# A change to a kernel

A Trainium2 kernel in raw Bass. Each change is traced through the code before it is run; then its result is given, and at the end why.

## The kernel

This version passes the check below. Parts that the changes do not touch are left out, as marked.

~~~python
from contextlib import ExitStack
import numpy as np
import concourse.bass as bass
from concourse import mybir
ALU = mybir.AluOpType
ACT = mybir.ActivationFunctionType
AX_X = mybir.AxisListType.X
F32 = mybir.dt.float32
BF16 = mybir.dt.bfloat16
I32 = mybir.dt.int32
P = 128
D = 128
MUL = 32
NA = 9
ROW_TILES = 16
HALF_TILES = 8
QUAD_TILES = 4
# ... lines 18 to 22 left out
BANK = 512
# ... lines 24 to 27 left out
GROUP = 8
# ... lines 29 to 31 left out
RING = 14
HALVES = 2
STAGED = 4
# ... lines 35 to 41 left out
MERGED = 4
QUADS = P // MERGED
TURNS = 3
X_QUADS = [c for c in range(QUADS) if c % GROUP in FETCHED[c // GROUP % 2]]
FILLED = 20
# ... lines 47 to 54 stand in the diff
C_COEF = C_IDENT + P
C_IOTA = C_COEF + 4 * NA
C_TURN = C_IOTA + WIN0
C_SWAP = C_TURN + P
C_SWAP2 = C_SWAP + P
# ... lines 60 to 77 left out
def constants(n_nodes):
# ... lines 79 to 95 left out
    row = np.where(lane % 2 == 0, lane // 2, P - 1 - lane // 2)
# ... lines 97 to 115 left out
def gnn_kernel(nc, x, src, dst, attr, weight, w_lin, w_tp, consts, out, tables, x1):
    g = Shared()
    g.N = x.shape[0]
    g.E = src.shape[0]
    g.RN = g.E // ROW_EDGES
    g.TN = g.E // P
    g.SRC_PASSES = -(-g.N // WIN0)
    g.PASSES1 = g.N // WIN + 1
    g.NB = g.N // (BATCH * P)
    assert g.RN == P and 2 <= g.NB <= 16 and g.NB % 2 == 0
    assert g.E == P * ROW_EDGES and g.N % 1024 == 0 and g.N <= 2 ** SRC_BITS
    with ExitStack() as ctx:
        def sb(name, shape, dt):
            return ctx.enter_context(nc.sbuf_tensor(name, shape, dt))
        g.turn = ctx.enter_context(nc.semaphore("turn"))
# ... lines 131 to 137 stand in the diff
        g.n_pass = sb("n_pass", [P, 3], I32)
        g.w_t = sb("w_t", [P, D], F32)
        g.mix = sb("mix", [P, NA, D], F32)
        g.tile_start = sb("tile_start", [P, g.TN], F32)
# ... lines 142 to 151 stand in the diff
            g.keys = sm("keys", [P, ROW_EDGES], F32)
            g.w_row = sm("w_row", [P, ROW_EDGES], F32)
            g.on = sm("on", [P, 2], F32)
            g.pair = sm("pair", [P, 5], F32)
            g.node_f = sm("node_f", [P, 3, QUADS], F32)
            setup(nc, g, src, dst, weight, w_lin, w_tp, consts)
            first_edges(nc, g, x, tables[0])
        norm_stage(nc, g, "norm0", x, x1, g.w_t[:])
        layer1(nc, g, x1, attr, out)
def link_farthest(nc, link, a, b, far, reach, miss, limit):
    link(nc.vector.scalar_tensor_tensor(out=far, in0=a, scalar=-limit / 2.0, in1=b, op0=ALU.add, op1=ALU.subtract))
# ... lines 163 to 168 left out
def setup(nc, g, src, dst, weight, w_lin, w_tp, consts):
    RN, TN = g.RN, g.TN
    with ExitStack() as ctx:
        def sb(name, shape, dt):
            return ctx.enter_context(nc.sbuf_tensor(name, shape, dt))
        def sem(name):
            return ctx.enter_context(nc.semaphore(name))
# ... lines 176 to 189 left out
        some = sb("some", [P, 4], F32)
# ... lines 191 to 199 left out
        pt = ctx.enter_context(nc.psum_tensor("pt", [P, 4, 512], F32))
# ... lines 201 to 225 left out
        def _(sp):
# ... lines 227 to 230 left out
            for to, from_scalars, from_vectors in loads:
                sp.dma_start(to[0:MUL, :], from_scalars).then_inc(weights_in, 16)
                for i in range(3):
                    sp.dma_start(to[MUL + i:P:3, :], from_vectors).then_inc(weights_in, 16)
        @block.gpsimd
        def _(pool):
            pool.wait_ge(row_no_made, 1)
            pool.sem_inc(g.turn, 1)
            for k, (to, row) in enumerate(((rows_i[0], src), (rows_i[1], dst), (g.w_row, weight))):
                pool.indirect_dma_start(to[:], None, row.rearrange("(r c) -> r c", r=RN),
                                        bass.IndirectOffsetOnAxis(ap=row_no[:], axis=0)).then_inc(rows_in[k], 16)
        @block.vector
        def _(dve):
            steps = [0]
            def link(ins):
                steps[0] += 1
                ins.then_inc(dve_step, 1)
                dve.wait_ge(dve_step, steps[0])
# ... lines 249 to 317 left out
            link(nc.vector.tensor_scalar(keep_a[:], some[:, 0:1], -1.0, 1.0, ALU.mult, ALU.add))
            nc.vector.tensor_copy(g.pair[:, 1:2], upper[:, 0:1])
            link(nc.vector.tensor_tensor(g.pair[:, 0:1], lower[:, 0:1], keep_a[:], ALU.mult))
            link(nc.vector.tensor_tensor(g.pair[:, 2:3], upper[:, 0:1], lower[:, 1:2], ALU.subtract))
            link(nc.vector.tensor_scalar(g.pair[:, 2:3], g.pair[:, 2:3], 1.0, keep_a[:], ALU.subtract, ALU.mult))
            link(nc.vector.tensor_tensor(g.pair[:, 3:4], lower[:, 1:2], lower[:, 0:1], ALU.subtract))
            link(nc.vector.tensor_scalar(g.pair[:, 3:4], g.pair[:, 3:4], 1.0, None, ALU.add))
            for k, col in enumerate((3, 0, 2)):
                link(nc.vector.tensor_scalar(shown_in[:, k, :], g.cst[:, C_IDENT:C_IDENT + P:MERGED],
                                             g.pair[:, col:col + 1], None, ALU.mult))
# ... lines 328 to 334 stand in the diff
            for c in range(3):
                place = g.cst[:, C_PLACE + c:C_PLACE + c + 1]
                link(nc.vector.tensor_scalar(g.node_f[:, c, :], extents, place, None, ALU.is_le))
                link(nc.vector.tensor_tensor(g.node_f[:, c, :], g.node_f[:, c, :], deltas, ALU.mult))
                link(nc.vector.tensor_tensor(g.node_f[:, c, :], g.node_f[:, c, :], firsts, ALU.add))
                link(nc.vector.tensor_scalar(g.node_f[:, c, :], g.node_f[:, c, :], place, None, ALU.add))
        @block.tensor
        def _(pe):
            ident = g.cst[:, C_IDENT:C_IDENT + P]
            turn = g.cst[:, C_TURN:C_TURN + P]
            pe.wait_ge(consts_in, 32)
            n = 0
            for which, q in col_groups:
# ... lines 348 to 350 left out
                for j in range(4):
                    k = 4 * q + j
                    last = nc.tensor.matmul(pt[:, n % 4, j * P:j * P + RN], rows_f[which][0:RN, k * P:(k + 1) * P],
                                            turn, start=True, stop=True)
                last.then_inc(group_done, 1)
# ... lines 356 to 358 left out
            for q in range(4):
                pe.wait_ge(group_out, n - 3)
                for j in range(4):
                    k = 4 * q + j
                    for part in range(2):
                        first = dst_parts[part][0:RN, k:k + 1].to_broadcast([RN, P])
                        last = nc.tensor.matmul(pt[:, n % 4, j * P:j * P + RN], first, turn_bf[:],
                                                start=(part == 0), stop=(part == 1))
                last.then_inc(group_done, 1)
# ... lines 368 to 381 left out
        def _(act):
            nc.scalar.memzero(g.acc[:]).then_inc(acc_zero, 1)
            cols = [g.src_col, g.dst_col]
            for n in range(n_groups):
# ... lines 386 to 393 left out
                nc.scalar.copy(o, i).then_inc(group_out, 1)
# ... lines 395 to 406 left out
def first_edges(nc, g, x, stage):
    n, RN = ROW_EDGES, g.RN
    R = ROW_TILES
    PS = g.SRC_PASSES
    L = MERGED
    GROUPS = QUADS // GROUP
# ... lines 413 to 416 left out
    COLS = QUADS + TURNS - 1
    OFFS = P + L
    PER = L * GROUPS
    LH = L // HALVES
# ... lines 421 to 432 left out
    with ExitStack() as ctx:
        def sb(name, shape, dt):
            return ctx.enter_context(nc.sbuf_tensor(name, shape, dt))
        def sem(name):
            return ctx.enter_context(nc.semaphore(name))
# ... lines 438 to 457 left out
        some = sb("edge_some", [P, 2], F32)
# ... lines 459 to 469 left out
        feat = sb("l_feat", [P, 2 * RING, D], F32)
        ones, minus = feat[:, 2 * RING - 1, :], feat[:, 2 * RING - 2, 0:P // 2].bitcast(BF16)
        first, last = feat[:, 2 * RING - 3, 0:R], feat[:, 2 * RING - 3, R:2 * R]
        rows_in = [[feat[:, (3 * z + c) * STAGED:(3 * z + c + 1) * STAGED, :] for c in range(3)] for z in range(2)]
        hot_of = [buf[:, i * WIN0:(i + 1) * WIN0] for buf in (g.keys, g.w_row) for i in range(GROUP)]
        place_b = ctx.enter_context(nc.psum_tensor("place_b", [P, 2 * BANK], F32))
        got = ctx.enter_context(nc.psum_tensor("got", [P, 2 * BANK], F32))
# ... lines 477 to 495 left out
        landings_cleared = sem("landings_cleared")
        first_turned = sem("first_turned")
# ... lines 498 to 511 left out
        feat_in = [sem(f"l_feat_in{i}") for i in range(RING)]
# ... lines 513 to 519 left out
        hot_made = sem("l0_hot_made")
        summed = sem("summed")
# ... lines 522 to 532 left out
        def next_group(hf, t, s, j, n, last):
            at = s * GROUPS + j + n
# ... lines 535 to 565 left out
        def _(sp):
# ... lines 567 to 592 left out
        def _(act):
            def split_step(b, i):
                quads = slice(b * STAGED, (b + 1) * STAGED)
# ... lines 596 to 602 left out
                if c < 2:
                    to = x_near[:, quads, 3 * c + part, :]
                else:
                    top = (P, 2 * REST, REST)[part]
                    to, rows = x_rest[0:top, quads, :], rows[0:top]
                nc.scalar.copy(to, rows).then_inc(split, 1)
            for s, (p, k) in enumerate(merges):
# ... lines 610 to 618 left out
                if s == n_short:
                    run_lo, run_hi = by_run(g.w_row)
                    nc.scalar.copy(w_lo, run_lo).then_inc(runs_copied, 1)
                    nc.scalar.copy(w_hi, run_hi).then_inc(w_saved, 1)
                elif whole(s, p, k):
                    both = pairs(w, p, k)
                    nc.scalar.copy(crossed(p, k)[:, :, 0, :], both[:, :, 1, :])
                    nc.scalar.copy(crossed(p, k)[:, :, 1, :], both[:, :, 0, :]).then_inc(w_saved, 1)
                else:
                    nc.scalar.copy(like(w_low, p, k), w_lo).then_inc(w_saved, 1)
# ... lines 629 to 631 left out
                nc.scalar.copy(key_hi, like(higher, p, k)).then_inc(high_moved, 1)
            act.wait_ge(cols_cut, 1)
            nc.scalar.copy(src_f[:], src_i).then_inc(cols_cast, 1)
            act.wait_ge(cols_cut, 2)
            act.wait_ge(w_moved, 2 * len(merges))
            nc.scalar.copy(dst_f, g.keys[:].bitcast(I32)).then_inc(cols_cast, 1)
            def by_lane(tab):
                return tab[:].rearrange("p (s t c) -> p s t c", s=L, t=R)
            for b in range(12):
# ... lines 641 to 647 left out
                nc.scalar.copy(tab[:, :, t:t + 4, 0:QUADS], turned).then_inc(cols_out, 1)
                nc.scalar.copy(tab[:, :, t:t + 4, QUADS:COLS], turned[:, :, :, 0:TURNS - 1]).then_inc(cols_out, 1)
            act.wait_ge(cols_out, 24)
            nc.scalar.memzero(pre[:, 0, :]).then_inc(zeroed, 1)
            def stage_part(wd, h, t, s):
                act.wait_ge(summed, h * GROUPS + (SUMMED0 - GROUPS))
                cols = bass.ds(t * COLS + (wd + s * (R * COLS)), QUADS)
                nc.scalar.copy(id_of[s % 2][:], id_tab[:, cols]).then_inc(staged, 1)
                nc.scalar.copy(src_of[s % 2][:], src_tab[:, cols]).then_inc(staged, 1)
# ... lines 657 to 707 left out
        def _(dve):
# ... lines 709 to 787 left out
            def link(ins):
                steps[0] += 1
                ins.then_inc(step, 1)
                dve.wait_ge(step, steps[0])
# ... lines 792 to 842 left out
            def hots(k, h, s, j):
                dve.wait_ge(staged, h * 3 + 3)
                dve.wait_ge(summed, k + (SUMMED0 - 1))
                for i in range(GROUP):
                    c = j * GROUP + i
                    made = nc.vector.tensor_scalar(hot_of[(j % 2) * GROUP + i], iota[KIND[j % 2][i]], src_of[s % 2][:, c:c + 1],
                                                   w_of[s % 2][:, c:c + 1], ALU.is_equal, ALU.mult)
                made.then_inc(hot_made, 1)
            def add_part(h, t, s, from_pass):
                at = dve.value_load(starts_row[0:1, bass.ds(t * OFFS + (P + s), 1)], min_val=0, max_val=g.N - 1)
                at = (at + from_pass).with_bounds(min_val=0, max_val=g.N - 1)
                dve.wait_ge(summed, h * GROUPS + (GROUPS + SUMMED0))
                dve.wait_ge(added, h + 2)
                to = g.acc[:, bass.ds(at, BANK)]
                nc.vector.tensor_tensor(to, to, pre[:, s % 2, :], ALU.add).then_inc(added, 1)
            with dve.Fori(0, n_turns) as wd:
                with dve.Fori(0, n_src) as ws:
# ... lines 860 to 897 left out
                    nc.vector.tensor_scalar(src_at, src_at, src_jump, None, ALU.add).then_inc(turn_step, 1)
# ... lines 899 to 905 left out
        def _(pool):
            pool.wait_ge(begun, 1)
            pool.sem_inc(landings_cleared, 1)
            for b in range(BATCHES):
                if b >= 2:
                    pool.wait_ge(left_made, 6 * b - 9)
                    pool.sem_inc(g.turn, 1)
                for c in range(3):
                    for i in range(STAGED):
                        quad = X_QUADS[(b * STAGED + i) % len(X_QUADS)]
# ... lines 916 to 921 left out
            pool.sem_inc(g.turn, 1)
            n_turns, n_src = loop_counts(pool)
            with pool.Fori(0, n_turns) as wd:
                with pool.Fori(0, n_src) as ws:
                    with pool.Fori(0, HALVES * R) as u:
                        for s in range(LH):
                            for j in range(GROUPS):
# ... lines 929 to 931 left out
                                pool.wait_ge(summed, k + (SUMMED0 - AHEAD + 1))
                                pool.sem_inc(g.turn, 1)
                                for m, i in enumerate(GATHERS[j % 2]):
# ... lines 935 to 939 left out
                                    ).then_inc(feat_in[landing % RING], 16)
                    pool.wait_ge(summed, (wd * PS + ws) * (R * PER) + (R * PER + SUMMED0))
                    pool.sem_inc(g.turn, 1)
                    for some in (feat_in[0:RING // 2], feat_in[RING // 2:RING]):
                        pool.inc_swdge_sem(some, [R * USES * 16] * len(some), mode="sub")
                    pool.sem_inc(landings_cleared, 1)
            pool.sem_inc(g.turn, 1)
        @block.tensor
        def _(pe):
            ident = g.cst[:, C_IDENT:C_IDENT + P]
            def keep_left(b, i):
                quads = slice(b * STAGED, (b + 1) * STAGED)
                c, part = i % 3, i // 3
                to = lefts[c].rearrange("p (a d) -> p a d", a=STAGED)
# ... lines 954 to 958 left out
                nc.tensor.matmul(to[0:top], minus[0:top, 0:top], high[0:top], start=False, stop=True,
                                 skip_group_check=True).then_inc(left_made, 1)
# ... lines 961 to 965 left out
            for b in range(12):
# ... lines 967 to 972 left out
                if b == 4:
                    pe.wait_ge(cols_made, 1)
                    nc.tensor.transpose(got[0:R, 0:P], first[:], ident).then_inc(first_turned, 1)
# ... lines 976 to 990 left out
            pe.sem_inc(summed, SUMMED0)
            pe.sem_inc(added, 2)
            def spread(k, t, lane_s, j):
                pe.wait_ge(copied, k + 1)
                for m, i in enumerate(FETCHED[j % 2]):
                    v = (j * GROUP + i) * L + lane_s
                    lane = g.ident_bf[:, v:v + 1].to_broadcast([P, P])
                    last = nc.tensor.matmul(place_b[:, m * P:(m + 1) * P], lane, pos[:, bass.ds(t * P, P)], start=True,
                                            stop=True)
                last.then_inc(placed, 1)
            def fetch(k, j):
# ... lines 1002 to 1005 left out
                pe.sem_inc(g.turn, 1)
                for m in range(NF[z]):
                    a = j // 2 * sum(NF) + z * NF[0] + m
                    to = got[:, m * P:(m + 1) * P]
# ... lines 1010 to 1013 left out
                    last = nc.tensor.matmul(to, rest_hot[z][:, m * P:(m + 1) * P], x_rest[:, a, :], start=False,
                                            stop=True)
                last.then_inc(got_made, 1)
            def sums(k, h, hf, t, s, j):
                places = pe_places(t, hf * LH + s, j)
# ... lines 1019 to 1021 left out
                pe.sem_inc(g.turn, 1)
                for i in range(GROUP):
                    if i == 0:
                        pe.wait_ge(hot_made, k + 1)
                    if i in FETCHED[j % 2]:
                        rows = msg[j % 2][:, FETCHED[j % 2].index(i), :]
                    else:
                        landing = gather_no(s, j) + GATHERS[j % 2].index(i)
                        pe.wait_ge(feat_in[landing % RING],
                                   t * (16 * USES // HALVES) + ((hf * R * USES // HALVES + landing // RING) * 16 + 16))
                        rows = feat[:, landing % RING, :]
                    made = nc.tensor.matmul(pre[:, s % 2, bass.ds(places[i], WIN0)], rows, hot_of[(j % 2) * GROUP + i],
                                            start=False, stop=(j == GROUPS - 1 and i == GROUP - 1),
                                            skip_group_check=True)
                made.then_inc(summed, 1)
            def pe_places(t, s, j):
                cols = bass.ds(t * OFFS + (s * QUADS + j * GROUP), GROUP)
                return nc.values_load_multi_w_load_instructions(
                    starts_row[0:1, cols], engines=[mybir.EngineType.PE], min_val=0, max_val=BANK - WIN0,
                    skip_runtime_bounds_check_because="the starts are set to zero where one lies past the last one that fits")[1]
# ... lines 1042 to 1044 left out
            pe.sem_inc(g.turn, 1)
            with pe.Fori(0, n_turns) as wd:
                with pe.Fori(0, n_src) as ws:
                    w = wd * PS + ws
                    pe.wait_ge(landings_cleared, w + 1)
# ... lines 1050 to 1067 left out
def norm_stage(nc, g, name, x_in, x_out, weights):
    NB = g.N // (BATCH * P)
    assert NB % SLOTS == 0 and NB > SLOTS
    with ExitStack() as ctx:
        def sb(n, shape, dt):
            return ctx.enter_context(nc.sbuf_tensor(f"{name}_{n}", shape, dt))
        def sem(n):
            return ctx.enter_context(nc.semaphore(f"{name}_{n}"))
# ... lines 1076 to 1082 left out
        shift = [sb(f"shift{i}", [P, BATCH], F32) for i in range(2)]
# ... lines 1084 to 1099 left out
        def _(sp):
            sp.sem_inc(free, SLOTS)
            with sp.Fori(0, NB // SLOTS) as i:
                for s in range(SLOTS):
                    b = i * SLOTS + s
                    sp.wait_ge(free, b + 1)
                    sp.dma_start(x_t[s][:], tiles(x_in)[bass.ds(b, 1)].squeeze(0)).then_inc(loaded[s], 16)
        @block.gpsimd
        def _(pool):
# ... lines 1109 to 1113 left out
        def _(pe):
            ident = g.cst[:, C_IDENT:C_IDENT + P]
            for b in range(NB):
                pe.wait_ge(free, b + (SLOTS - 1))
                nodes = g.acc[:, b * (BATCH * P):(b + 1) * (BATCH * P)].rearrange("f (p a) -> f a p", a=BATCH)
                for a in range(BATCH):
                    to = y[:, b % 2, a * P:(a + 1) * P]
                    if weights is not None:
                        last = nc.tensor.matmul(to, nodes[:, a, :], weights, start=True, stop=True)
                    else:
                        last = nc.tensor.transpose(to, nodes[:, a, :], ident)
                last.then_inc(y_made, 1)
        @block.scalar
        def _(act):
# ... lines 1128 to 1130 left out
            def norm(b, s):
                act.wait_ge(shift_made, b + 1)
                for a in range(BATCH):
                    last = nc.scalar.activation(z[s][:, a, :], z[s][:, a, :], ACT.Identity,
                                                bias=shift[s % 2][:, a:a + 1], scale=rstd[s % 2][:, a:a + 1])
                last.then_inc(normed, 1)
            def store(b, s):
                act.wait_ge(normed, b + 1)
                act.dma_start(tiles(x_out)[bass.ds(b, 1)].squeeze(0), z[s][:]).then_inc(stored[s], 16)
# ... lines 1140 to 1157 left out
        def _(dve):
            def measure(i, s, first):
# ... lines 1160 to 1164 left out
                nc.vector.tensor_tensor(z[s][:], x_t[s][:], y[:, s % 2, :].rearrange("p (a d) -> p a d", a=BATCH),
                                        ALU.add).then_inc(free, 1)
# ... lines 1167 to 1172 left out
                dve.sem_inc(g.turn, 1)
# ... lines 1174 to 1176 left out
                nc.vector.tensor_scalar(var[s % 2][:], mv[s % 2][:, :, 1], EPS, None, ALU.add).then_inc(var_made, 1)
            def scale(b, s, first):
# ... lines 1179 to 1183 left out
                nc.vector.scalar_tensor_tensor(shift[s % 2][:], mv[s % 2][:, :, 0], -1.0, rstd[s % 2][:],
                                               ALU.mult, ALU.mult).then_inc(shift_made, 1)
            for s in range(SLOTS):
                measure(0, s, True)
                if s >= 1:
                    scale(s - 1, s - 1, s < 3)
            with dve.Fori(1, NB // SLOTS) as i:
                for s in range(SLOTS):
# ... lines 1192 to 1202 stand in the diff
    with ExitStack() as ctx:
        def sb(name, shape, dt):
            return ctx.enter_context(nc.sbuf_tensor(name, shape, dt))
        def sem(name):
# ... lines 1207 to 1215 stand in the diff
        group = [sb(f"group{z}", [P, NA, GROUP_WIN], F32) for z in range(2)]
        quad = ctx.enter_context(nc.psum_tensor("quad", [P, Q, 512], F32))
        attr_t = ctx.enter_context(nc.psum_tensor("attr_t", [P, 2, 512], F32))
        mixed = ctx.enter_context(nc.psum_tensor("mixed", [P, 512], F32))
        y = ctx.enter_context(nc.psum_tensor("y", [P, BATCH * P], F32))
        x_t = [sb(f"x_t{i}", [P, BATCH, D], F32) for i in range(2)]
        z_t = [sb(f"z_t{i}", [P, BATCH, D], F32) for i in range(2)]
        x_last = sb("x_last", [P, BATCH, D], F32)
        z_last = sb("z_last", [P, BATCH, D], F32)
        stats = sb("stats", [P, BATCH, 6], F32)
        mv = sb("mv", [P, BATCH, 2], F32)
        var, std, rstd, shift = [sb(name, [P, BATCH], F32) for name in ("var", "std", "rstd", "shift")]
        NE = g.NB - 1
        EARLY = RN - g.NB
        zero_made = sem("zero_made")
# ... lines 1231 to 1245 stand in the diff
        x_here = [sem(f"x_here{i}") for i in range(2)]
        x_last_here = sem("x_last_here")
        x_used = sem("x_used")
        y_made = sem("y_made")
# ... lines 1250 to 1264 left out
            return ap.rearrange("(b p a) d -> b p a d", p=P, a=BATCH)
        def batch_of(r):
            return r - EARLY if EARLY <= r < EARLY + NE else None
        def in_slot(w, e):
# ... lines 1269 to 1293 stand in the diff
            for z in range(2):
                sp.wait_ge(attr_here[z], n_loads * (8 * RN) + 16 * (1 - z))
            sp.sem_inc(loads_ended, 1)
# ... lines 1297 to 1321 stand in the diff
        def _(act):
            def normalize(w, e):
                b = w * NE + e
                act.wait_ge(var_made, b + 1)
                nc.scalar.activation(std[:], var[:], ACT.Sqrt).then_inc(std_made, 1)
                act.wait_ge(shift_made, b + 1)
                for a in range(BATCH):
                    done = nc.scalar.activation(z_t[e % 2][:, a, :], z_t[e % 2][:, a, :], ACT.Identity,
                                                bias=shift[:, a:a + 1], scale=rstd[:, a:a + 1])
# ... lines 1331 to 1356 stand in the diff
                for r in range(EARLY, RN):
                    clear_and_copy(r, r % 2, batch_of(r))
            act.wait_ge(last_step, LAST_VAR)
            nc.scalar.activation(std[:], var[:], ACT.Sqrt).then_inc(last_step, 1)
            act.wait_ge(last_step, LAST_SHIFT)
            for a in range(BATCH):
                done = nc.scalar.activation(z_last[:, a, :], z_last[:, a, :], ACT.Identity, bias=shift[:, a:a + 1],
# ... lines 1364 to 1367 left out
            passes_run = act.value_load(g.n_pass[0:1, 1:2], min_val=1, max_val=g.PASSES1)
            for s in range(2):
                act.wait_ge(stored[s], passes_run * ((NE + 1 - s) // 2 * 16) + 16)
            act.sem_inc(g.turn, 1)
# ... lines 1372 to 1378 stand in the diff
            def turn_attr(v, v_half, z):
                pe.wait_ge(attr_here[z], v_half * 16 + 16)
                pe.wait_ge(hot_made, v * 2 + 1)
                pe.sem_inc(g.turn, 1)
                edges = attr_in[z][:].rearrange("t (e m) -> t e m", m=NA)
# ... lines 1384 to 1415 stand in the diff
                            for a in range(BATCH):
                                last = nc.tensor.transpose(y[:, a * P:(a + 1) * P], nodes_of(e)[:, a, :],
                                                           g.cst[:, C_IDENT:C_IDENT + P])
                            last.then_inc(y_made, 1)
                    pe.wait_ge(quad_added, u * 4 + 8)
                    pe.wait_ge(acc_added, u + 2)
# ... lines 1422 to 1435 stand in the diff
            for a in range(BATCH):
                nc.tensor.transpose(quad[:, a, 0:P], nodes_of(NE)[:, a, :], g.cst[:, C_IDENT:C_IDENT + P]
                                    ).then_inc(last_turned, 1)
        @block.vector
        def _(dve):
            def layer1_tables(dve):
                TN, Q, R = g.TN, QUAD_TILES, ROW_TILES
                l1_steps = [0]
                def link(ins):
                    l1_steps[0] += 1
                    ins.then_inc(l1_step, 1)
                    dve.wait_ge(l1_step, l1_steps[0])
                coef = g.cst[:, C_COEF:C_COEF + 4 * NA].rearrange("p (m c) -> p m c", c=4)
                nc.vector.tensor_tensor(g.mix[:, :, 0:MUL], g.w_scalar[:].unsqueeze(1).to_broadcast([P, NA, MUL]),
                                        coef[:, :, 0:1].to_broadcast([P, NA, MUL]), ALU.mult)
                vec = g.mix[:, :, MUL:D].rearrange("p m (w k) -> p m w k", k=3)
                for wv, m0, m1 in ((g.w_vec[0], 0, 4), (g.w_vec[1], 4, NA)):
                    s4 = [P, m1 - m0, MUL, 3]
                    nc.vector.tensor_tensor(vec[:, m0:m1], wv[:].unsqueeze(1).unsqueeze(3).to_broadcast(s4),
                                            coef[:, m0:m1, 1:4].unsqueeze(2).to_broadcast(s4), ALU.mult)
                keep = g.keep[:, 1:2]
                starts = g.tile_start[:]
                by4 = starts.rearrange("p (a b) -> p a b", b=Q)
# ... lines 1459 to 1485 stand in the diff
                dve.wait_ge(hot_made, u * 2 + (h + 3))
                nc.vector.tensor_tensor(hot[:], g.cst[:, C_IOTA:C_IOTA + WIN].unsqueeze(1).to_broadcast(s3),
# ... lines 1488 to 1513 stand in the diff
            def measure(w, e):
                b = w * NE + e
                dve.wait_ge(y_made, b + 1)
                dve.wait_ge(x_here[e % 2], in_slot(w, e) * 16 + 16)
                dve.wait_ge(stored[e % 2], in_slot(w, e) * 16 + 16)
                nc.vector.tensor_tensor(z_t[e % 2][:], x_t[e % 2][:], y[:].rearrange("p (a d) -> p a d", a=BATCH),
                                        ALU.add).then_inc(x_used, 1)
# ... lines 1521 to 1524 left out
                dve.sem_inc(g.turn, 1)
# ... lines 1526 to 1528 left out
                nc.vector.tensor_scalar(var[:], mv[:, :, 1], EPS, None, ALU.add).then_inc(var_made, 1)
# ... lines 1530 to 1533 left out
                nc.vector.scalar_tensor_tensor(shift[:], mv[:, :, 0], -1.0, rstd[:], ALU.mult,
                                               ALU.mult).then_inc(shift_made, 1)
            dve.sem_inc(x_used, 2)
            with passes(dve) as w:
# ... lines 1538 to 1555 stand in the diff
                    row(i, 0)
                    row(i, 1)
                for r in range(EARLY, RN):
                    row(r // 2, r % 2, last=(r == RN - 1))
# ... lines 1560 to 1568 stand in the diff
            dve.wait_ge(x_last_here, 16)
            for a in range(BATCH):
                dve.wait_ge(last_turned, a + 1)
                nc.vector.tensor_tensor(z_last[:, a, :], x_last[:, a, :], quad[:, a, 0:P], ALU.add).then_inc(last_step, 1)
# ... lines 1573 to 1579 left out
            nc.vector.tensor_scalar(var[:], mv[:, :, 1], EPS, None, ALU.add).then_inc(last_step, 1)
# ... lines 1581 to 1583 left out
            nc.vector.scalar_tensor_tensor(shift[:], mv[:, :, 0], -1.0, rstd[:], ALU.mult,
                                           ALU.mult).then_inc(last_step, 1)
_INS = ["x", "src", "dst", "edge_attr_9", "edge_weight", "L0_gnn_W"] + [f"L1_gnn_w{k}" for k in range(5)]
def kernel(**inputs):
# ... lines 1588 to 1598 left out
    x1 = nc.dram_tensor("x1", (n, D), F32, kind="Internal").ap()
# ... lines 1600 to 1602 left out
~~~

## The check

Each version is built for the chip and then run in the instruction-level simulator with its race detector on. The run must end, and the outputs must be finite and agree with the reference within bounds. A version can fail by a data race, a semaphore race, a deadlock, NaN or inf, wrong values, a read of memory that it has not written, or a refusal by the build. The simulator fills memory that was never written with NaN and refuses most reads of bytes that still belong to an earlier tile.

## Change 1, to the kernel above

~~~diff
--- before.py
+++ after.py
@@ -47,8 +47,7 @@
 WIN = 16
 QUAD_WIN = 56
 GROUP_WIN = 192
-TILE_BITS = 6
-QUAD_BITS = 8
+ROW_SLOTS = 2
 BATCH = 4
 SLOTS = 4
 C_IDENT = 0
@@ -131,7 +130,7 @@
         g.cst = sb("cst", [P, C_ALL], F32)
         g.ident_bf = sb("ident_bf", [P, g.RN + 1], BF16)
         g.acc = sb("acc", [P, g.N + BANK], F32)
-        g.src_col = sb("src_col", [P, g.TN + ROW_TILES], F32)
+        g.src_col = sb("src_col", [P, g.TN + ROW_SLOTS * ROW_TILES], F32)
         g.dst_col = sb("dst_col", [P, g.TN], F32)
         g.keep = sb("keep", [P, 2], F32)
         g.jump = sb("jump", [P, 2], F32)
@@ -142,10 +141,7 @@
         g.w_scalar = sb("w_scalar", [P, MUL], F32)
         g.w_vec = [sb(f"w_vec{i}", [P, MUL], F32) for i in range(2)]
         g.dst_rel = g.dst_col
-        g.tile_offs = sb("tile_offs", [P, g.TN // QUAD_TILES], I32)
-        g.quad_offs = sb("quad_offs", [P, g.RN], I32)
         g.row_f = sb("row_f", [P, g.RN], F32)
-        g.row_start = sb("row_start", [P, g.RN], I32)
         with ExitStack() as mid:
             def sm(name, shape, dt):
                 return mid.enter_context(nc.sbuf_tensor(name, shape, dt))
@@ -328,7 +324,7 @@
             dve.sem_inc(pairs_made, 1)
             nc.vector.tensor_scalar(g.pair[:, 4:5], g.pair[:, 0:1], float(CENTER), None, ALU.add)
             dve.wait_ge(group_out, len(col_groups))
-            nc.vector.tensor_copy(g.src_col[:, TN:TN + ROW_TILES], g.src_col[:, 0:ROW_TILES])
+            nc.vector.tensor_copy(g.src_col[:, TN:TN + ROW_SLOTS * ROW_TILES], g.src_col[:, 0:ROW_SLOTS * ROW_TILES])
             dve.wait_ge(weights_in, 16 * 12)
             dve.wait_ge(pairs_shown, 1)
             extents, firsts, deltas = [pb[:, 1, k * QUADS:(k + 1) * QUADS] for k in range(3)]
@@ -1192,11 +1188,6 @@
                     measure(i, s, False)
                     scale(i * SLOTS + (s - 1), (s - 1) % SLOTS, False)
             scale(NB - 1, SLOTS - 1, False)
-def offset_in(word, k, bits, most):
-    if k == 0:
-        return 0
-    low = (word >> (bits * (k - 1))) if k > 1 else word
-    return (low & (2 ** bits - 1)).with_bounds(min_val=0, max_val=most)
 def layer1(nc, g, x1, attr, out):
     RN, TN = g.RN, g.TN
     H, Q, R = HALF_TILES, QUAD_TILES, ROW_TILES
@@ -1207,9 +1198,10 @@
             return ctx.enter_context(nc.semaphore(name))
         zero_bf = sb("zero_bf", [P, NA * QUAD_WIN], BF16)
         off_f = sb("off_f", [P, TN], F32)
-        word_f = sb("word_f", [P, TN // QUAD_TILES], F32)
-        ids = [sb(f"ids{h}", [P, H], I32) for h in range(2)]
-        feat = sb("feat", [P, R, D], F32)
+        tile_offs = sb("tile_offs", [P, TN // Q, Q - 1], I32)
+        row_offs = sb("row_offs", [P, RN + 1, Q], I32)
+        ids = [[sb(f"ids{z}_{h}", [P, H], I32) for h in range(2)] for z in range(ROW_SLOTS)]
+        feat = [sb(f"feat{z}", [P, R, D], F32) for z in range(ROW_SLOTS)]
         attr_in = [sb(f"attr_in{z}", [R, P * NA], F32) for z in range(2)]
         hot = sb("hot", [P, H, WIN], F32)
         attr_hot = [sb(f"attr_hot{h}", [P, H, NA, WIN], F32) for h in range(2)]
@@ -1231,15 +1223,14 @@
         move_step = sem("move_step")
         l1_step = sem("l1_step")
         ids_made = sem("ids_made")
-        feat_in = [sem(f"feat_in{t}") for t in range(R)]
+        feat_in = [[sem(f"feat_in{z}_{q}") for q in range(R // Q)] for z in range(ROW_SLOTS)]
         attr_here = [sem(f"attr_here{z}") for z in range(2)]
-        attr_turned = sem("attr_turned")
-        feat_used = sem("feat_used")
+        first_turned = sem("first_turned")
+        half_summed = sem("half_summed")
         hot_step = sem("hot_step")
         hot_made = sem("hot_made")
         quad_added = sem("quad_added")
         group_zero = sem("group_zero")
-        group_used = sem("group_used")
         acc_added = sem("acc_added")
         loads_ended = sem("loads_ended")
         landings_cleared = sem("feat_cleared")
@@ -1269,25 +1260,33 @@
             return w * ((NE + 1 - e % 2) // 2) + e // 2
         def passes(eng):
             return eng.Fori(0, eng.value_load(g.n_pass[0:1, 1:2], min_val=1, max_val=g.PASSES1))
+        SUMMED = 2 * RN + 1
+        def pass_begun(w):
+            return w * SUMMED + 2 * ROW_SLOTS
+        def all_mixed(w):
+            return pass_begun(w) + SUMMED
+        def summed(w, r, h):
+            return w * SUMMED + r * 2 + (h + 1 + 2 * ROW_SLOTS)
         @block.sync
         def _(sp):
             attr_rows = attr.rearrange("(r t e) m -> r t (e m)", t=R, e=P)
-            def load_attr(v, row, z):
-                sp.wait_ge(attr_turned, v + 1)
+            def load_attr(row, z):
                 sp.dma_start(attr_in[z][:], attr_rows[bass.ds(row, 1)].squeeze(0)).then_inc(attr_here[z], 16)
-            sp.sem_inc(attr_turned, 2)
-            load_attr(0, 0, 0)
+            load_attr(0, 0)
+            sp.wait_ge(first_turned, 1)
             def load_x(w, e):
                 sp.wait_ge(x_used, w * NE + max(e + 1, 2))
                 sp.dma_start(x_t[e % 2][:], batches(x1)[e]).then_inc(x_here[e % 2], 16)
             sp.dma_start(x_last[:], batches(x1)[NE]).then_inc(x_last_here, 16)
             with passes(sp) as w:
                 with sp.Fori(0, EARLY // 2) as i:
-                    load_attr(w * RN + i * 2 + 1, i * 2 + 1, 1)
-                    load_attr(w * RN + i * 2 + 2, i * 2 + 2, 0)
+                    for z in range(2):
+                        sp.wait_ge(half_summed, summed(w, i * 2, z * 2 - 4))
+                        load_attr(i * 2 + (z + 1), 1 - z)
                 load_x(w, 0)
                 for r in range(EARLY, RN):
-                    load_attr(w * RN + r + 1, (r + 1) % RN, (r + 1) % 2)
+                    sp.wait_ge(half_summed, summed(w, r - 2, 0))
+                    load_attr((r + 1) % RN, (r + 1) % 2)
                     if r + 1 - EARLY < NE:
                         load_x(w, r + 1 - EARLY)
             n_loads = sp.value_load(g.n_pass[0:1, 1:2], min_val=1, max_val=g.PASSES1)
@@ -1297,25 +1296,23 @@
         @block.gpsimd
         def _(pool):
             with passes(pool) as w:
-                with pool.Fori(0, RN) as r:
-                    u = w * RN + r
+                with pool.Fori(0, RN // ROW_SLOTS) as i:
+                    for z in range(ROW_SLOTS):
+                        for h in range(2):
+                            pool.wait_ge(ids_made, w * (RN * 2) + i * (2 * ROW_SLOTS) + (z * 2 + h + 1))
+                            pool.wait_ge(half_summed, summed(w, i * ROW_SLOTS, (z - ROW_SLOTS) * 2 + h))
+                            pool.sem_inc(g.turn, 1)
+                            for t in range(h * H, h * H + H):
+                                pool.indirect_dma_start(
+                                    feat[z][:, t, :], None, x1,
+                                    bass.IndirectOffsetOnAxis(ap=ids[z][h][:, t % H:t % H + 1], axis=0),
+                                ).then_inc(feat_in[z][t // Q], 16)
+                for z in range(ROW_SLOTS):
                     for q in range(R // Q):
-                        if q % 2 == 0:
-                            pool.wait_ge(ids_made, u * 2 + (q // 2 + 1))
-                        pool.wait_ge(feat_used, u * R + 4 * q + 4)
-                        pool.sem_inc(g.turn, 1)
-                        for t in range(Q * q, Q * q + Q):
-                            pool.indirect_dma_start(
-                                feat[:, t, :], None, x1,
-                                bass.IndirectOffsetOnAxis(ap=ids[t // H][:, t % H:t % H + 1], axis=0),
-                            ).then_inc(feat_in[t], 16)
-                for t in range(R):
-                    pool.wait_ge(feat_in[t], 16 * RN)
-                pool.wait_ge(feat_used, w * (RN * R) + (RN * R + R))
-                pool.wait_ge(ids_made, w * (RN * 2) + (RN * 2 + 2))
+                        pool.wait_ge(feat_in[z][q], 16 * Q * (RN // ROW_SLOTS))
+                pool.wait_ge(half_summed, all_mixed(w))
                 pool.sem_inc(g.turn, 1)
-                for some in (feat_in[0:H], feat_in[H:R]):
-                    pool.inc_swdge_sem(some, [16 * RN] * H, mode="sub")
+                pool.inc_swdge_sem(sum(feat_in, []), [16 * Q * (RN // ROW_SLOTS)] * (ROW_SLOTS * R // Q), mode="sub")
                 pool.sem_inc(landings_cleared, 1)
             pool.sem_inc(g.turn, 1)
         @block.scalar
@@ -1331,26 +1328,23 @@
                 done.then_inc(normed, 1)
                 act.wait_ge(normed, b + 2)
                 act.dma_start(batches(out)[e], z_t[e % 2][:]).then_inc(stored[e % 2], 16)
-            act.sem_inc(group_used, 2)
             act.sem_inc(normed, 1)
             for s in range(2):
                 act.sem_inc(stored[s], 16)
-            for h in range(2):
-                nc.scalar.copy(ids[h][:], g.src_col[:, h * H:h * H + H]).then_inc(ids_made, 1)
+            for z in range(ROW_SLOTS):
+                for h in range(2):
+                    cols = z * R + h * H
+                    nc.scalar.copy(ids[z][h][:], g.src_col[:, cols:cols + H]).then_inc(ids_made, 1)
             with passes(act) as w:
                 def clear_and_copy(r, z, e=None):
-                    u = w * RN + r
-                    act.wait_ge(group_used, u + 1)
+                    act.wait_ge(half_summed, summed(w, r, -2))
                     nc.scalar.memzero(group[z][:]).then_inc(group_zero, 1)
                     for h in range(2):
-                        for t in range(h * H, h * H + H):
-                            act.wait_ge(feat_in[t], r * 16 + 16)
-                        nc.scalar.copy(ids[h][:], g.src_col[:, bass.ds(r * R + (R + h * H), H)]
+                        act.wait_ge(half_summed, summed(w, r, h))
+                        nc.scalar.copy(ids[z][h][:], g.src_col[:, bass.ds(r * R + (ROW_SLOTS * R + h * H), H)]
                                        ).then_inc(ids_made, 1)
                         if h == 0 and e is not None:
                             normalize(w, e)
-                act.wait_ge(landings_cleared, w + 1)
-                act.sem_inc(g.turn, 1)
                 with act.Fori(0, EARLY // 2) as i:
                     for z in range(2):
                         clear_and_copy(i * 2 + z, z)
@@ -1372,7 +1366,7 @@
             act.wait_ge(last_stored, 16)
         @block.tensor
         def _(pe):
-            pe.sem_inc(feat_used, R)
+            pe.sem_inc(half_summed, 2 * ROW_SLOTS)
             pe.sem_inc(landings_cleared, 1)
             pe.sem_inc(quad_added, R // Q)
             pe.sem_inc(acc_added, 2)
@@ -1384,32 +1378,38 @@
                 for m in range(NA):
                     last = nc.tensor.transpose(attr_t[:, z, m * R:(m + 1) * R], edges[:, :, m],
                                                g.cst[0:R, C_IDENT:C_IDENT + R])
-                last.then_inc(attr_turned, 1)
+                return last
             def nodes_of(b):
                 return g.acc[:, b * (BATCH * P):(b + 1) * (BATCH * P)].rearrange("f (p a) -> f a p", a=BATCH)
-            turn_attr(0, 0, 0)
+            def tile_places(r, h):
+                cols = bass.ds(r * (R - R // Q) + h * (H - H // Q), H - H // Q)
+                places = nc.values_load_multi_w_load_instructions(
+                    tile_offs[0:1].rearrange("p a b -> p (a b)")[:, cols], engines=[mybir.EngineType.PE], min_val=0,
+                    max_val=QUAD_WIN - WIN,
+                    skip_runtime_bounds_check_because="offsets are set to zero where one lies past the window")[1]
+                return [0, *places[0:Q - 1], 0, *places[Q - 1:]]
+            turn_attr(0, 0, 0).then_inc(first_turned, 1)
             pe.wait_ge(zero_made, 1)
             with passes(pe) as w:
-                def row(r, z, v_half, e=None):
+                def row(r, half_r, z, v_half, e=None):
                     u = w * RN + r
                     turn_attr(u + 1, v_half, 1 - z)
-                    for q in range(R // Q):
-                        word = pe.value_load(g.tile_offs[0:1, bass.ds(r * (R // Q) + q, 1)], min_val=0,
-                                             max_val=2 ** (3 * TILE_BITS) - 1)
-                        pe.wait_ge(quad_added, u * 4 + q + 1)
-                        nc.tensor.matmul(quad[:, q, 0:NA * QUAD_WIN], zero_bf[0:1, 0:P], zero_bf[0:1, :],
-                                         start=True, stop=False, skip_group_check=True)
-                        if q % 2 == 0:
-                            pe.wait_ge(hot_made, u * 2 + (q // 2 + 4))
-                        bank = quad[:, q, 0:NA * QUAD_WIN].rearrange("p (m n) -> p m n", m=NA)
-                        for t in range(Q * q, Q * q + Q):
-                            off = offset_in(word, t % Q, TILE_BITS, QUAD_WIN - WIN)
-                            pe.wait_ge(feat_in[t], r * 16 + 16)
-                            nc.tensor.matmul(bank[:, :, bass.ds(off, WIN)], feat[:, t, :],
-                                             attr_hot[t // H][:, t % H, :, :], start=False,
-                                             stop=(t % Q == Q - 1), skip_group_check=True
-                                             ).then_inc(feat_used, 1)
-                        if q == 1 and e is not None:
+                    for h in range(2):
+                        places = tile_places(r, h)
+                        for q in (2 * h, 2 * h + 1):
+                            pe.wait_ge(quad_added, u * 4 + q + 1)
+                            nc.tensor.matmul(quad[:, q, 0:NA * QUAD_WIN], zero_bf[0:1, 0:P], zero_bf[0:1, :],
+                                             start=True, stop=False, skip_group_check=True)
+                            if q % 2 == 0:
+                                pe.wait_ge(hot_made, u * 2 + (h + 4))
+                            bank = quad[:, q, 0:NA * QUAD_WIN].rearrange("p (m n) -> p m n", m=NA)
+                            pe.wait_ge(feat_in[z][q], half_r * (16 * Q) + 16 * Q)
+                            for t in range(Q * q, Q * q + Q):
+                                last = nc.tensor.matmul(bank[:, :, bass.ds(places[t % H], WIN)], feat[z][:, t, :],
+                                                        attr_hot[h][:, t % H, :, :], start=False,
+                                                        stop=(t % Q == Q - 1), skip_group_check=True)
+                        last.then_inc(half_summed, 1)
+                        if h == 0 and e is not None:
                             pe.wait_ge(acc_added, u + 2)
                             pe.wait_ge(x_used, w * NE + e + 2)
                             pe.sem_inc(g.turn, 1)
@@ -1422,14 +1422,15 @@
                     for m in range(NA):
                         last = nc.tensor.matmul(mixed[:, 0:GROUP_WIN], g.mix[:, m, :], group[z][:, m, :],
                                                 start=(m == 0), stop=(m == NA - 1))
-                    last.then_inc(group_used, 1)
+                    return last
                 pe.wait_ge(landings_cleared, w + 1)
                 pe.sem_inc(g.turn, 1)
                 with pe.Fori(0, EARLY // 2) as i:
                     for z in range(2):
-                        row(i * 2 + z, z, w * (RN // 2) + i + z)
+                        row(i * 2 + z, i, z, w * (RN // 2) + i + z)
                 for r in range(EARLY, RN):
-                    row(r, r % 2, w * (RN // 2) + (r // 2 + r % 2), batch_of(r))
+                    last_mixed = row(r, r // 2, r % 2, w * (RN // 2) + (r // 2 + r % 2), batch_of(r))
+                last_mixed.then_inc(half_summed, 1)
             passes_run = pe.value_load(g.n_pass[0:1, 1:2], min_val=1, max_val=g.PASSES1)
             pe.wait_ge(acc_added, passes_run * RN + 2)
             pe.sem_inc(g.turn, 1)
@@ -1459,27 +1460,21 @@
                 off4 = off_f[:].rearrange("p (a b) -> p a b", b=Q)
                 quad_first = starts.rearrange("p (a b c) -> p a b c", b=R // Q, c=Q)[:, :, :, 0]
                 offq = off_f[:, 0:TN // Q].rearrange("p (a b) -> p a b", b=R // Q)
-                def pack(offs, words, bits, out):
-                    shift = float(2 ** bits)
-                    link(nc.vector.scalar_tensor_tensor(words, offs[:, :, 3], shift, offs[:, :, 2], ALU.mult, ALU.add))
-                    link(nc.vector.scalar_tensor_tensor(words, words, shift, offs[:, :, 1], ALU.mult, ALU.add))
-                    link(nc.vector.tensor_scalar(out, words, keep, None, ALU.mult))
-                assert 2 ** TILE_BITS > QUAD_WIN - WIN and 2 ** QUAD_BITS > GROUP_WIN - QUAD_WIN
-                assert 3 * QUAD_BITS <= 24
                 link(nc.vector.tensor_tensor(off4[:, :, 1:Q], by4[:, :, 1:Q],
                                              by4[:, :, 0:1].to_broadcast([P, TN // Q, Q - 1]), ALU.subtract))
-                pack(off4, word_f[:], TILE_BITS, g.tile_offs[:])
+                nc.vector.memset(row_offs[:], 0)
+                link(nc.vector.tensor_scalar(tile_offs[:], off4[:, :, 1:Q], keep, None, ALU.mult))
                 link(nc.vector.tensor_tensor(offq, quad_first, quad_first[:, :, 0:1].to_broadcast([P, RN, R // Q]),
                                              ALU.subtract))
-                pack(offq, word_f[:, 0:RN], QUAD_BITS, g.quad_offs[:])
+                link(nc.vector.tensor_scalar(row_offs[:, 0:RN, 1:Q], offq[:, :, 1:Q], keep, None, ALU.mult))
                 link(nc.vector.tensor_scalar(off_f[:], starts, keep, None, ALU.mult))
                 nc.vector.tensor_tensor(g.dst_rel[:], g.dst_col[:], off_f[:], ALU.subtract)
                 link(nc.vector.tensor_copy(g.row_f[:], off_f[:].rearrange("p (a b) -> p a b", b=R)[:, :, 0]))
-                link(nc.vector.tensor_copy(g.row_start[:], g.row_f[:]))
+                link(nc.vector.tensor_copy(row_offs[:, 1:RN + 1, 0], g.row_f[:]))
             layer1_tables(dve)
             nc.vector.memset(zero_bf[:], 0.0).then_inc(zero_made, 1)
             dve.sem_inc(hot_made, 3)
-            def hots(u, r, h, z):
+            def hots(u, r, h, z, ready):
                 cols = bass.ds(r * R + h * H, H)
                 s3, s4 = [P, H, WIN], [P, H, NA, WIN]
                 by_tile = attr_t[:, z, 0:NA * R].rearrange("p (m t) -> p t m", m=NA)
@@ -1488,26 +1483,28 @@
                                         g.dst_rel[:, cols].unsqueeze(2).to_broadcast(s3),
                                         ALU.is_equal).then_inc(hot_step, 1)
                 dve.wait_ge(hot_step, u * 2 + (h + 1))
-                dve.wait_ge(attr_turned, u + 3)
-                dve.wait_ge(feat_used, u * R + (h * H + H))
+                dve.wait_ge(half_summed, ready)
                 nc.vector.tensor_tensor(attr_hot[h][:], hot[:].unsqueeze(2).to_broadcast(s4),
                                         by_tile[:, h * H:h * H + H, :].unsqueeze(3).to_broadcast(s4),
                                         ALU.mult).then_inc(hot_made, 1)
-            def add_quads(u, r, z, h):
-                word = dve.value_load(g.quad_offs[0:1, bass.ds(r, 1)], min_val=0, max_val=2 ** (3 * QUAD_BITS) - 1)
+            def row_places(r):
+                start, *quads = nc.values_load_multi_w_load_instructions(
+                    row_offs[0:1].rearrange("p a b -> p (a b)")[:, bass.ds(r * Q, Q)],
+                    engines=[mybir.EngineType.DVE], min_val=0, max_val=g.N,
+                    skip_runtime_bounds_check_because="offsets are set to zero where one lies past the window")[1]
+                return start, [0] + [off.with_bounds(min_val=0, max_val=GROUP_WIN - QUAD_WIN) for off in quads]
+            def add_quads(w, r, z, h, offs):
+                u = w * RN + r
+                dve.wait_ge(half_summed, summed(w, r, h))
                 for q in range(2 * h, 2 * h + 2):
-                    off = offset_in(word, q, QUAD_BITS, GROUP_WIN - QUAD_WIN)
                     if q:
                         dve.wait_ge(quad_added, u * 4 + (q + 4))
                     else:
                         dve.wait_ge(group_zero, u + 1)
-                    dve.wait_ge(feat_used, u * R + (R + 4 * q + 4))
-                    to = group[z][:, :, bass.ds(off, QUAD_WIN)]
+                    to = group[z][:, :, bass.ds(offs[q], QUAD_WIN)]
                     nc.vector.tensor_tensor(to, to, quad[:, q, 0:NA * QUAD_WIN].rearrange("p (m n) -> p m n", m=NA),
                                             ALU.add).then_inc(quad_added, 1)
-            def add_row(u, r, z):
-                at = dve.value_load(g.row_start[0:1, bass.ds(r, 1)], min_val=0, max_val=g.N)
-                dve.wait_ge(group_used, u + 3)
+            def add_row(u, at):
                 dve.wait_ge(acc_added, u + 2)
                 to = g.acc[:, bass.ds(at, GROUP_WIN)]
                 nc.vector.tensor_tensor(to, to, mixed[:, 0:GROUP_WIN], ALU.add).then_inc(acc_added, 1)
@@ -1538,18 +1535,20 @@
                 def row(i, z, first=False, last=False):
                     r = i * 2 + z
                     u = w * RN + r
-                    add_quads(u, r, z, 0)
+                    start_before, offs = row_places(r)
+                    add_quads(w, r, z, 0, offs)
                     if not first:
-                        add_row(u - 1, r - 1, 1 - z)
+                        add_row(u - 1, start_before)
                     if not last:
-                        hots(u + 1, r + 1, 0, 1 - z)
+                        hots(u + 1, r + 1, 0, 1 - z, summed(w, r, 0))
                     if isinstance(r, int) and batch_of(r) is not None:
                         measure(w, batch_of(r))
-                    add_quads(u, r, z, 1)
+                    add_quads(w, r, z, 1, offs)
                     if not last:
-                        hots(u + 1, r + 1, 1, 1 - z)
-                hots(w * RN, 0, 0, 0)
-                hots(w * RN, 0, 1, 0)
+                        hots(u + 1, r + 1, 1, 1 - z, summed(w, r, 1))
+                dve.wait_ge(first_turned, 1)
+                hots(w * RN, 0, 0, 0, pass_begun(w))
+                hots(w * RN, 0, 1, 0, pass_begun(w))
                 row(0, 0, first=True)
                 row(0, 1)
                 with dve.Fori(1, EARLY // 2) as i:
@@ -1560,9 +1559,11 @@
                 jump = g.jump[:, 1:2]
                 nc.vector.tensor_scalar(g.dst_rel[:], g.dst_rel[:], jump, None, ALU.subtract).then_inc(move_step, 1)
                 nc.vector.tensor_scalar(g.row_f[:], g.row_f[:], jump, None, ALU.add).then_inc(move_step, 1)
-                add_row(w * RN + RN - 1, RN - 1, 1)
+                last_start = dve.value_load(row_offs[0:1, RN, 0:1], min_val=0, max_val=g.N)
+                dve.wait_ge(half_summed, all_mixed(w))
+                add_row(w * RN + RN - 1, last_start)
                 dve.wait_ge(move_step, w * 3 + 2)
-                nc.vector.tensor_copy(g.row_start[:], g.row_f[:]).then_inc(move_step, 1)
+                nc.vector.tensor_copy(row_offs[:, 1:RN + 1, 0], g.row_f[:]).then_inc(move_step, 1)
                 dve.wait_ge(move_step, w * 3 + 3)
                 dve.wait_ge(normed, w * NE + (NE + 1))
                 dve.sem_inc(g.turn, 1)
~~~

### Trace

1. Hunks in order.
- Constants: `TILE_BITS`, `QUAD_BITS` go and `ROW_SLOTS = 2` comes.
- `g.src_col` grows from TN+16 to TN+32 columns. `g.tile_offs`, `g.quad_offs`, `g.row_start` leave the outer scope. The setup copy now fills 32 tail columns.
- `offset_in` goes. `layer1` gains `tile_offs` [P,512,3] and `row_offs` [P,129,4], plus two slots of `ids` and `feat`; `word_f` goes.
- Semaphores: `feat_in` becomes 2x4. `attr_turned`, `feat_used`, `group_used` give way to `first_turned` and `half_summed`.
- SP, Pool, ACT and DVE waits are rewritten on `summed(w, r, h)`. PE and DVE load unpacked offsets through multi-register loads.

2. Counts, with RN=128. PE gives 4 first, then one per half row, then one for `last_mixed`: 257 a pass. Half h of row r brings the count to 257w+4+2r+h+1, which equals `summed(w,r,h)`. The end of pass w is 257w+261, which equals `all_mixed(w)` and `pass_begun(w+1)`. All increments come from PE, and matmuls complete in program order by the Trainium skill's tensor engine page. No other engine can fill a count.

3. Attribute loads. For i=0, z=0 in pass 0 the wait is 1, and slot 1 is unused. For z=1 the wait is 3, already met by the initial 4. Does that overwrite row 0 in slot 0 unread? `sp.wait_ge(first_turned, 1)` comes before it and closes this. At i=5 the waits are 21 and 23, the first halves of rows 8 and 9, whose turns read rows 9 and 10 from those slots. In pass 1, i=0, z=1 waits 260; row 127's turn of row 0 is covered at 259. Unrolled rows wait for `summed(w, r - 2, 0)`, after the turn of row r-1. The load of row r+1 needs only row r-2, so SP and PE form no cycle. The final count stays 64x16=1024 a pass, plus 16 for slot 0.

4. Ids. ACT makes 4 copies first (rows 0 and 1), then row r writes ids for row r+2. Pool at row p, half h needs 256w+2p+h+1. Row 0 needs 1 and row 2 needs 5, the first loop copy. Row 0 of pass 1 needs 257, the copy at r=126, h=0, which reads columns 2048 to 2055. The last copy ends at column 2079, the last of TN+32. The tail comes from setup after `dve.wait_ge(group_out, len(col_groups))`, which counts every column group.

5. Can ACT overwrite ids while a gather reads them? It waits for `summed(w,r,h)`. Those matmuls waited on both `feat_in[z][q]` of that half, so all eight gathers had landed. The removed direct waits are covered.

6. Landings. Each `feat_in[z][q]` gets 4x16=64 a row, and PE waits for `half_r*64+64`. Could another row's gather fill the 64? Pool's wait works out to 257w+2p+h+1, which is `summed(w, p-2, h)` within the pass, so the next use of a slot is issued only after PE has passed that wait. Only the full sum is used, as the DMA page requires. At p=3, h=1 the wait is 8, row 1's second half. After 64 uses the value is 4096. Pool waits for all eight, then `all_mixed(w)`, then subtracts 4096 from eight names. PE alone else waits on them and is then held by `landings_cleared`. The Trainium skill does not say what the largest subtrahend is.

7. Group buffers. ACT clears for row r at `summed(w,r,-2)`, the first half of row r-1. The mix of row r-2 was issued before that half. At w=1, r=0 the wait is 260, row 127's second half, after row 126's mix. At r=1 it is 262, after `last_mixed`. DVE still waits on `group_zero`, so the clear comes before the add.

8. DVE. `add_quads(..., 0)` waits for row r's first half, which follows the mix of r-1 on PE, so `add_row(u - 1, start_before)` reads a finished `mixed`. PE overwrites `mixed` only at `acc_added >= u+2`. The last row waits for `all_mixed(w)`. Each quad q has its own 2 KiB bank, and PE's `quad_added` wait of 4u+q+1 is kept, so DVE reading banks 0 and 1 does not meet PE in 2 and 3.

9. Hots. `hots(u+1, h)` waits for `summed(w,r,h)`. That covers the last read of `attr_hot[h]` and the turn of row u+1 at the head of row u. Row 0 uses `first_turned` and `pass_begun(w)`. PE's next turn into a bank waits for `hot_made` v*2+1, both halves of row v-2. No bank conflict opens.

10. Is there a cycle in the late rows? PE signals half 0 before waiting for `acc_added, u + 2`. From PE, DVE needs only that signal to add row u-1. `normalize` needs DVE's variance, and ACT reaches it after `summed(w,r,0)`. None of these waits for half 1, so they proceed.

11. Tables. `tile_offs` takes 12 words a row and 6 a half; places become `[0,a,b,c,0,d,e,f]`, matching t%8. At r=127, h=1 the words are 1530 to 1535, the last of 1536. PE reads after `zero_made`, behind the linked write. `row_offs` row r holds the start of r-1 and three quad offsets of r. Row 0's start and row 128's offsets come from `memset`. Is the unlinked memset ordered before the partial writes? The linked `tile_offs` operation follows the memset on DVE's strict FIFO, and DVE waits for its increment before the partial writes. The end-of-pass rewrite follows `last_start` and waits on `move_step` before any reload. Bounds: 136+56=192, 40+16=56, and N+192 fits N+512.

12. Space. The outer scope shrinks by about 3 KiB, which helps `first_edges`. Layer 1 grows by 6144+2064+8192+128-5120=11408 bytes. Its buffers come to roughly 140 KiB at the largest N, well under 208 KiB. Operands are legal: float to int32 DVE writes in SBUF, and SBUF reads by gathers and register loads.

13. Is the name `first_turned` a clash? `first_edges` also makes `sem("first_turned")`, but its ExitStack closes before layer 1. Other names there differ with apparent care (`l0_hot_made`, `feat_cleared`). Whether the builder refuses a reused semaphore name does not show in printed lines, so this remains a risk and no finding. Register pressure from six places a half is no larger than the eight in `pe_places`.

14. Weighing. No count, slot or bank fails. The riskiest new access is the gather into `feat[z]` and the reuse of its ids, closed by `pool.wait_ge(half_summed, summed(...))` and ACT's wait for the same half. The residual doubt is a builder refusal over the repeated name. The forecast is a pass.

Verdict before the run: it passes the check (chance of passing: 77 in 100).

### Result

The version passed the check. It also gave the right result on a Trainium2 chip.

## Why change 1 passed

A near version failed with a data race:

~~~text
RaceCondition: Single-core race (core 0)
WRITE(attr_in0) without proper synchronization with prior op WRITE(attr_in0) that updates attr_here0 to 16, but this WRITE only waited on attr_here0 >= 0. Both are SDMA packets (numbered per (queue, engine) ring, over the whole run, in the order their producers registered them): prior is packets on HWDGE queue of SP (qSPDynamicHW) engines 0,1,2,3,4,5,6,7,8,9,10,11,12,13,14,15 (#48 on engine 0); current is packets on HWDGE queue of SP (qSPDynamicHW) engines 0,1,2,3,4,5,6,7,8,9,10,11,12,13,14,15 (#51 on engine 0): same ring (engine 0), but no packet from #48 up to (not including) #51 carries DMB [cut]
[cut]
~~~

From that version to this one:

~~~diff
--- before.py
+++ after.py
@@ -1274,4 +1274,5 @@
                 sp.dma_start(attr_in[z][:], attr_rows[bass.ds(row, 1)].squeeze(0)).then_inc(attr_here[z], 16)
             load_attr(0, 0)
+            sp.wait_ge(first_turned, 1)
             def load_x(w, e):
                 sp.wait_ge(x_used, w * NE + max(e + 1, 2))
~~~

The new attribute loads wait on `half_summed`, which PE raises by 4 before any row has run. For `i = 0` the two waits in `sp.wait_ge(half_summed, summed(w, i * 2, z * 2 - 4))` come to 1 and 3, so the initial 4 already meets both. The second load puts row 2 into slot 0, where `load_attr(0, 0)` put row 0.

The line that holds it back is `sp.wait_ge(first_turned, 1)`. PE increments `first_turned` after the last transpose of row 0, and those transposes waited for `attr_here[0]` to reach 16. So row 0 has landed and been read before SP issues row 2.

The near version differs only by that line. Its message names two writes of `attr_in0` on SP's queue, the first taking `attr_here0` to 16, the second ordered by no wait on it. The pair is likely row 0 and row 2: the issue order is row 0, `x_last`, row 1, row 2, which fits #48 and #51. The deciding rule is the DMA page's: two DMAs on one engine or queue are not ordered without a completion wait. The message applies the same rule.

The kernel before the change was protected by `sp.wait_ge(attr_turned, v + 1)`: for `v` = 2 it needs 3, the initial 2 plus row 0's turn. The near version on a chip: not run.

The trace in hindsight. The forecast was right. Step 3 decided it: it computed the waits 1 and 3, saw that the initial 4 meets them, and closed slot 0 with `sp.wait_ge(first_turned, 1)`, the exact line the near version lacks. The recount agrees: 257 increments a pass, gather waits of 257w+2p+h+1, 4096 per landing semaphore, table words 1530 to 1535, and 11408 bytes of growth. The result settles step 13's doubt over the repeated name `first_turned`, and step 6's over the subtraction of 4096 on eight semaphores. Step 12's total of about 140 KiB rested partly on left-out sizes, though the printed assertion on `g.NB` does cap N at 8192, and step 13's view of the other names was a guess.

To carry over. When a per-buffer "consumed" semaphore is replaced by a shared progress count that starts above zero, compute the first trips' waits and find, for each one already met, what orders the reuse of a buffer loaded before the loop. Two DMAs that write the same bytes of a buffer need a wait that implies the first has landed, even on one queue.
